# A change to a kernel

A Trainium2 kernel in raw Bass for eight cores. Each change is traced through the code before it is run; then its result is given, and at the end why.

## The inputs

From the reference program:

~~~python
kernel_name = 'mk_early_fusion_d1_tok_img256_r4_07d63d'
~~~

The reference program's inputs, by name, type and shape, before any split over the cores:

~~~text
x: float32 [8, 1, 1024, 64]
txt: float32 [8, 512, 64]
L0_tok_d_gamma_batched: float32 [1024, 1024]
L0_tok_Wq: float32 [64, 64]
L0_tok_bq: float32 [64]
L0_tok_Wk: float32 [64, 64]
L0_tok_bk: float32 [64]
L0_tok_Wv: float32 [64, 64]
L0_tok_bv: float32 [64]
L0_tok_Wo: float32 [64, 64]
L0_tok_bo: float32 [64]
L0_tok_prelu_a: float32 []
L0_attn_fw_norm: float32 [64]
L0_attn_fw_in_proj: float32 [256, 64]
L0_attn_fw_conv_w: float32 [128, 4]
L0_attn_fw_conv_b: float32 [128]
L0_attn_fw_x_proj: float32 [36, 128]
L0_attn_fw_dt_w: float32 [128, 4]
L0_attn_fw_dt_b: float32 [128]
L0_attn_fw_A_log: float32 [128, 16]
L0_attn_fw_D: float32 [128]
L0_attn_fw_out_proj: float32 [64, 128]
L0_attn_bw_norm: float32 [64]
L0_attn_bw_in_proj: float32 [256, 64]
L0_attn_bw_conv_w: float32 [128, 4]
L0_attn_bw_conv_b: float32 [128]
L0_attn_bw_x_proj: float32 [36, 128]
L0_attn_bw_dt_w: float32 [128, 4]
L0_attn_bw_dt_b: float32 [128]
L0_attn_bw_A_log: float32 [128, 16]
L0_attn_bw_D: float32 [128]
L0_attn_bw_out_proj: float32 [64, 128]
L0_ffn_attention_mask: float32 [8, 1, 1, 1024]
L0_ffn_wr: float32 [64, 1]
L0_ffn_br: float32 [1]
L0_ffn_w1: float32 [64, 256]
L0_ffn_b1: float32 [256]
L0_ffn_w2: float32 [256, 64]
L0_ffn_b2: float32 [64]
~~~

## The kernel

This version passes the check below. Parts that the changes do not touch are left out, as marked.

~~~python
from contextlib import ExitStack
import concourse.bass as bass
import concourse.mybir as mybir
from concourse.alu_op_type import AluOpType as ALU
F32 = mybir.dt.float32
BF16 = mybir.dt.bfloat16
ACT = mybir.ActivationFunctionType
AX_X = mybir.AxisListType.X
NCORES = 8
P = 128
DM = 64
TI, TX = 1024, 512
L = TI + TX
NT, NI = L // P, TI // P
DI = 128
NS = 16
RK = 4
CH = 512
NC = L // CH
TC = CH // P
HID = 4 * DM
KK = L // 2 - 1
EPS = 1e-5
TAPS = 4
UNITS = [(1, 2), (0, 0), (0, 1), (1, 1), (0, 2), (1, 0)]
NU = len(UNITS)
# ... lines 27 to 40 stand in the diff
def at_least(eng, sem, value):
    if value > 0:
        eng.wait_ge(sem, value)
def build(nc, T, out):
    with ExitStack() as ctx:
        def sb(name, shape, dt=F32):
            return ctx.enter_context(nc.sbuf_tensor(name, shape, dt))
        def sem(name):
            return ctx.enter_context(nc.semaphore(name))
        psum = ctx.enter_context(nc.psum_tensor("psum", [P, 8, 512], F32))
        bank = [psum[:, i, :] for i in range(8)]
        W = {}
        packs = {}
        for pname, pack in (("mix", PACK_MIX), ("ssm", PACK_SSM), ("ffn", PACK_FFN)):
            packs[pname] = sb(f"{pname}_weights", [P, width(pack)])
            o = 0
            for name, n in pack:
                W[name] = packs[pname][:, o:o + n]
                o += n
        ident = W["ident"]
# ... lines 61 to 68 stand in the diff
        q_ext = sb("q_ext", [P, TI])
        k_ext = sb("k_ext", [P, TI])
        v_all = sb("v_all", [P, NI, DM])
        mixed = sb("mixed", [P, 4, CH])
        r_t = sb("r_t", [P, 2, CH])
        y_bias = sb("y_bias", [P, TC, DM])
# ... lines 75 to 77 left out
        x_rms = sb("x_rms", [P, NC, TC, 2, DM])
        stat = sb("stat", [P, NC, 10, TC])
        S1, MEAN, VE, LOG, R0, NW, RSTD, VAR, RSTD2, R2 = range(10)
        x_pair = sb("x_pair", [P, L + 8])
        xc = sb("xc", [P, 2, L])
        sz = sb("sz", [P, 2, L])
# ... lines 84 to 107 stand in the diff
        stat3 = sb("stat3", [P, 10, NT])
        WT, Q = VAR, RSTD2
        row_sum = sb("row_sum", [P, 2, NT])
        threshold = sb("threshold", [P, NT])
        later = sb("later", [P, 1])
        ones_b = sb("ones_b", [P, P], BF16)
# ... lines 114 to 123 left out
        pick_done = sem("pick_filled")
        qk_mm, qk_copied = sem("qk_multiplied"), sem("qk_copied")
        v_mm = sem("v_multiplied")
        sc_mm, sc_mixed, ret_mm = sem("scores_multiplied"), sem("scores_mixed"), sem("retained_added")
# ... lines 128 to 131 left out
        xn_turned, xn_copied = sem("normed_turned"), sem("normed_copied")
        conv_mm, silu_done = sem("conv_multiplied"), sem("silu_done")
        raw_mm, rep_mm = sem("raw_delta_multiplied"), sem("bc_multiplied")
# ... lines 135 to 147 stand in the diff
        x_summed = sem("x_summed")
        turned3, xt_copied = sem("turned3"), sem("xl_turned_copied")
        row_mm, row_copied = sem("weight_row_multiplied"), sem("weight_row_copied")
# ... lines 151 to 157 left out
        def tiles(c):
            return slice(TC * c, TC * (c + 1))
        def cols(c):
            return slice(CH * c, CH * (c + 1))
# ... lines 162 to 183 stand in the diff
            other = c - 1 if d == 0 else c + 1
            return max(chunk_ready(x) for x in (c, other) if 0 <= x < NC)
        TURN_BANK = {0: 4, 1: 5, 2: 5}
# ... lines 187 to 193 stand in the diff
            sp.dma_start(packs["mix"][:, :], T["pack_mix"]).then_inc(mix_in, 16)
            for i in range(8):
                hh, s = i // 4, 2 * (i % 4)
# ... lines 197 to 213 stand in the diff
                    .then_inc(out_stored, 16)
            sp.wait_ge(out_stored, 32)
        @block.gpsimd
# ... lines 217 to 258 stand in the diff
            pool.wait_ge(x_summed, NC)
            pool.wait_ge(final, 5)
            g_.tensor_tensor(y_out[:, 0:TC, :], y_out[:, 0:TC, :], x_sum[:, 0:TC, :], ALU.add).then_inc(out_ready, 1)
        @block.scalar
        def _(act):
            a = nc.scalar
            act.dma_start(resid[:, NI:NT, :], T["txt"].rearrange("(t p) d -> p t d", p=P)).then_inc(txt_in, 16)
            act.dma_start(packs["ssm"][:, :], T["pack_ssm"]).then_inc(ssm_in, 16)
            act.dma_start(packs["ffn"][:, :], T["pack_ffn"]).then_inc(ffn_in, 16)
            nc.scalar.preload_act_table_set("natural_log_exp_and_others")
            for i in range(2):
                act.wait_ge(qk_mm, i + 1)
                a.activation(q_ext[:, cols(i)], bank[i][:, :], ACT.Copy)
                a.activation(k_ext[0:DM, cols(i)], bank[i][DM:P, :], ACT.Copy).then_inc(qk_copied, 1)
            act.wait_ge(v_mm, 1)
            a.activation(v_all[:, :, :], bank[2][:, :].rearrange("p (s d) -> p s d", s=NI), ACT.Copy).then_inc(qk_copied, 1)
            def retained(hh):
                act.wait_ge(ret_mm, NI * (hh + 1))
                a.activation(r_t[:, hh, :], bank[4 + hh][:, :], ACT.Copy).then_inc(ret_copied, 1)
            def roots(c):
                n = chunk_ready(c) - 1
                for k, (step, src) in enumerate(((6, VE), (13, R2))):
# ... lines 281 to 283 left out
                    a.activation(stat[:, c, R0, :], stat[:, c, LOG, :], ACT.Exp, scale=-0.5).then_inc(ln_exp, 1)
            def normed(c):
# ... lines 286 to 288 left out
                a.activation(x_pair[DM:P, 2 + CH * c:2 + CH * (c + 1)], bank[TURN_BANK[c]][DM:P, :], ACT.Copy).then_inc(xn_copied, 1)
            def silus(u):
                d, c = UNITS[u]
                act.wait_ge(conv_mm, 2 * u + 1)
                a.activation(xc[:, d, cols(c)], bank[CONV_BANK[u]][:, :], ACT.Silu, bias=W["conv_b"][:, d:d + 1]).then_inc(silu_done, 1)
                act.wait_ge(conv_mm, 2 * u + 2)
                a.activation(sz[:, d, cols(c)], bank[CONV_BANK[u] + 1][:, :], ACT.Silu).then_inc(silu_done, 1)
            def raw(u):
                d, _ = UNITS[u]
                act.wait_ge(raw_mm, u + 1)
# ... lines 299 to 337 stand in the diff
            retained(0)
            roots(0)
            retained(1)
# ... lines 341 to 345 left out
            for u in range(2, NU):
                silus(u)
            act.wait_ge(prep_v, 5)
# ... lines 349 to 356 stand in the diff
                a.activation(stat3[:, LOG, tiles(c)], stat3[:, VE, tiles(c)], ACT.Ln).then_inc(n3_log, 1)
                act.wait_ge(n3_log, m + 1)
                a.activation(stat3[:, R0, tiles(c)], stat3[:, LOG, tiles(c)], ACT.Exp, scale=-0.5).then_inc(n3_exp, 1)
            def turned(m):
                c = FINAL_ORDER[m]
                act.wait_ge(turned3, m + 1)
                for odd in range(2):
                    a.activation(xl_t[0:DM, cols(c)].rearrange("p (t o q) -> p t o q", o=2, q=P)[:, :, odd, :],
                                 SIDE[DM * odd:DM * (odd + 1), 0:2 * P].rearrange("p (t q) -> p t q", q=P),
                                 ACT.Copy).then_inc(xt_copied, 1)
            def weight_row(m):
# ... lines 368 to 387 stand in the diff
                    a.activation(hid[:, hg, cols(FINAL_ORDER[m])], bank[HID_BANKS[m] + hg][:, :], ACT.Gelu_apprx_tanh,
                                 bias=W["b_1"][:, hg:hg + 1]).then_inc(hid_done, 1)
            def ffn_out(m):
                c = FINAL_ORDER[m]
                act.wait_ge(ffn_mm, m + 1)
                for odd in range(2):
                    rows = slice(DM * odd, DM * (odd + 1))
# ... lines 395 to 414 left out
        def _(pe):
            t_ = nc.tensor
            def mm(o, lhsT, rhs, start=True, stop=True, **kw):
                return t_.matmul(o, lhsT, rhs, start=start, stop=stop, **kw)
# ... lines 419 to 421 left out
            for i in range(2):
                mm(bank[i][:, :], W["w_qk"], x_t[:, cols(i)]).then_inc(qk_mm, 1)
# ... lines 424 to 428 left out
            def score(j):
                hh, s = divmod(j, NI)
                at_least(pe, sc_mixed, j - 3)
                mm(bank[j % 4][:, :], k_ext[:, s * P:(s + 1) * P], q_ext[:, cols(hh)]).then_inc(sc_mm, 1)
            def retain(j):
                hh, s = divmod(j, NI)
                rows = slice(DM * (s % 2), DM * (s % 2) + DM)
                pe.wait_ge(sc_mixed, j + 1)
# ... lines 437 to 451 left out
            def conv(u):
# ... lines 453 to 456 left out
                at_least(pe, silu_done, 2 * max((w + 1 for w in range(u) if CONV_BANK[w] == CONV_BANK[u]), default=0))
                if 0 < CONV_BANK[u] + 1 < 4:
                    pe.wait_ge(sc_mixed, 2 * NI)
                mm(bank[CONV_BANK[u]][:, :], tap_w[:, d, 0, :], x_pair[:, o:o + CH], stop=False)
                mm(bank[CONV_BANK[u]][:, :], tap_w[:, d, 1, :], x_pair[:, o + 2:o + 2 + CH], start=False).then_inc(conv_mm, 1)
                mm(bank[CONV_BANK[u] + 1][:, :], gate_w[:, d, :], x_pair[:, at:at + CH]).then_inc(conv_mm, 1)
# ... lines 463 to 500 stand in the diff
                    if j % 2 == 0:
                        pe.wait_ge(gamma_in[j // 2], 16)
                    score(j)
# ... lines 504 to 518 left out
                if j == NI + 3:
                    mixer_out(0)
            mixer_out(1)
            turn(0)
            conv(1)
# ... lines 524 to 541 stand in the diff
                last.then_inc(turned3, 1)
            def router(m):
                pe.wait_ge(ffn_in, 16)
                pe.wait_ge(xt_copied, 2 * m + 2)
                mm(SIDE[:, :], W["w_r"], xl_t[:, cols(FINAL_ORDER[m])]).then_inc(row_mm, 1)
            def weight_columns(m):
                pe.wait_ge(row_copied, m + 1)
                for q in range(TC):
# ... lines 550 to 579 stand in the diff
                for hg in range(2):
                    mm(bank[HID_BANKS[m] + hg][:, :], W["w_1"][:, hg * P:(hg + 1) * P], xl_t[:, cols(FINAL_ORDER[m])])\
                        .then_inc(hid_mm, 1)
            def ffn_out(m):
                c = FINAL_ORDER[m]
                for hg in range(2):
                    pe.wait_ge(hid_done, 2 * m + hg + 1)
                    last = mm(bank[HID_BANKS[m]][:, :], W["w_2"][:, hg * P:(hg + 1) * P], hid[:, hg, cols(c)],
                              start=hg == 0, stop=hg == 1)
# ... lines 589 to 594 stand in the diff
            def ranks(k):
                j = COMPARE_ORDER[k]
                pe.wait_ge(compared, k + 1)
                for t in range(j, NT):
                    last = mm(bank[3][:, t:t + 1], higher[:, j, t * P:(t + 1) * P], ones_b[:, 0:1],
                              start=False, stop=k == NT - 1, skip_group_check=True)
# ... lines 601 to 622 left out
        def _(dve):
# ... lines 624 to 627 left out
            def mix(j):
# ... lines 629 to 632 left out
                v.tensor_tensor(mixed[:, j % 4, :], gamma[:, hh, s, :], bank[j % 4][:, :], ALU.mult).then_inc(sc_mixed, 1)
            def prelus(hh):
# ... lines 635 to 639 left out
                v.tensor_tensor(y_bias[:, :, :], y, bias, ALU.add).then_inc(prelu, 1)
                dve.wait_ge(prelu, n + 1)
                v.tensor_scalar(y_neg[:, :, :], y_bias[:, :, :], 0.0, W["slope"][:, 0:1], ALU.min, ALU.mult).then_inc(prelu, 1)
# ... lines 643 to 652 left out
            def norm(c):
# ... lines 654 to 676 left out
                for i, step in enumerate(steps):
# ... lines 678 to 680 left out
                    if i == 0 and c >= TI // CH:
                        dve.wait_ge(txt_in, 16)
                    if i == 6:
                        dve.wait_ge(ln_exp, 2 * n + 1)
                    if i == 14:
# ... lines 686 to 739 stand in the diff
                mix(j)
            dve.wait_ge(ssm_in, 16)
            for d in range(2):
                v.scalar_tensor_tensor(
                    tap_w[:, d, :, :],
                    W["in_x"][:, d * DI:(d + 1) * DI].rearrange("p (o c) -> p o c", o=1).to_broadcast([P, 2, DI]),
# ... lines 746 to 748 left out
                v.tensor_scalar(gate_w[:, d, :], W["in_z"][:, d * DI:(d + 1) * DI], W["norm"][:, d:d + 1], None,
                                ALU.mult).then_inc(prep_v, 1)
            dve.wait_ge(a_exp, 1)
            v.tensor_scalar(a_neg[:, :], a_neg[:, :], -1.0, None, ALU.mult).then_inc(prep_v, 1)
# ... lines 753 to 766 left out
            v.tensor_reduce(later[:, :], W["before"], AX_X, ALU.add).then_inc(thr, 1)
            dve.wait_ge(thr, 1)
            for j in range(NT):
                v.tensor_scalar(threshold[:, j:j + 1], later[:, :], -1.0, float(KK - (NT - 1 - j) * P),
                                ALU.mult, ALU.add).then_inc(thr, 1)
            v.memset(xl_t[DM:P, :], 1.0)
# ... lines 773 to 781 stand in the diff
                def st(k):
                    return stat3[:, k, tiles(c)]
                todo = [
                    lambda: v.tensor_reduce(st(S1), x, AX_X, ALU.add),
                    lambda: v.tensor_scalar(st(MEAN), st(S1), 1.0 / DM, None, ALU.mult),
                    lambda: v.tensor_tensor(y, x, over(st(MEAN), DM), ALU.subtract),
                    lambda: v.tensor_tensor(sq, y, y, ALU.mult),
                    lambda: v.tensor_reduce(st(VAR), sq, AX_X, ALU.add),
                    lambda: v.tensor_scalar(st(VE), st(VAR), 1.0 / DM, EPS, ALU.mult, ALU.add),
                    *newton(st, RSTD, VE),
                    lambda: v.tensor_tensor(y, y, over(st(RSTD), DM), ALU.mult),
                ]
                assert len(todo) == N3_OPS
                for i in steps:
                    at_least(dve, n3, N3_OPS * m + i)
                    if i == 0:
                        dve.wait_ge(added, max(k + 1 for k in range(NU) if UNITS[k][1] == c))
                    if i == 6:
                        dve.wait_ge(n3_exp, m + 1)
                    todo[i]().then_inc(n3, 1)
            def weight_column(m):
                dve.wait_ge(wcol_mm, m + 1)
                v.tensor_copy(stat3[:, WT, tiles(FINAL_ORDER[m])], SIDE[:, 0:TC]).then_inc(wcol_done, 1)
            def compare(j):
# ... lines 806 to 810 left out
                last = v.scalar_tensor_tensor(hi[:, lo:up], w_row[:, lo:up], w, W["before"], ALU.is_le, ALU.mult,
                                              accum_out=row_sum[:, 0, j:j + 1])
                if j < NT - 1:
                    last = v.tensor_scalar(hi[:, up:L], w_row[:, up:L], w, 0.0, ALU.is_le, ALU.add,
                                           accum_out=row_sum[:, 1, j:j + 1])
                last.then_inc(compared, 1)
            def last_gate():
                d, c = UNITS[NU - 1]
# ... lines 819 to 842 stand in the diff
            skip(NU - 1)
            last_gate()
# ... lines 845 to 858 left out
            dve.wait_ge(compared, NT)
            dve.wait_ge(thr, 1 + NT)
            q = st3(Q)
            v.tensor_tensor(q, row_sum[:, 0, :], threshold[:, :], ALU.add).then_inc(final, 1)
            dve.wait_ge(final, 1)
            v.tensor_tensor(q, q, row_sum[:, 1, :], ALU.add).then_inc(final, 1)
            dve.wait_ge(final, 2)
            dve.wait_ge(ranked, NT)
            v.tensor_tensor(q, bank[3][:, 0:NT], q, ALU.is_lt).then_inc(final, 1)
            dve.wait_ge(final, 3)
            v.tensor_tensor(q, q, st3(WT), ALU.mult).then_inc(final, 1)
            dve.wait_ge(final, 4)
            dve.wait_ge(y_turned, NC)
            for k, (lo, up) in enumerate(((0, 8), (8, NT))):
                v.tensor_tensor(y_out[:, lo:up, :], bank[4 + k][:, 0:(up - lo) * DM].rearrange("p (t d) -> p t d", d=DM),
                                over(q[:, lo:up], DM), ALU.mult).then_inc(final, 1)
            dve.wait_ge(final, 6)
            dve.wait_ge(x_summed, NC)
            v.tensor_tensor(y_out[:, TC:NT, :], y_out[:, TC:NT, :], x_sum[:, TC:NT, :], ALU.add).then_inc(final, 1)
def pack(layout, arrays):
    import numpy as np
    parts = []
# ... lines 881 to 883 left out
    return np.ascontiguousarray(np.concatenate(parts, axis=1))
def layouts(I):
# ... lines 886 to 890 left out
    def both(n):
        return [np.asarray(I[f"L0_attn_{d}_{n}"]) for d in ("fw", "bw")]
    def side(arrays):
        return np.concatenate(arrays, axis=1)
    def down(*arrays):
        return np.concatenate(arrays, axis=0)
# ... lines 897 to 903 stand in the diff
    A["w_o2"] = down(tok("Wo"), tok("Wo"))
    A["b_o"] = np.repeat(tok("bo")[None], P, axis=0)
    A["slope"] = np.repeat(tok("prelu_a").reshape(1, 1), P, axis=0)
    A["ident"] = eye
    A["in_x"] = side([down(w[0:DI].T, w[0:DI].T) for w in both("in_proj")])
    none = np.zeros((DM, DI), np.float32)
    A["in_z"] = side([down(none, w[DI:].T) if d == 0 else down(w[DI:].T, none) for d, w in enumerate(both("in_proj"))])
    taps = [w.T if d == 0 else w.T[::-1] for d, w in enumerate(both("conv_w"))]
# ... lines 912 to 925 stand in the diff
    A["b_2"] = col(np.concatenate([ffn("b2"), ffn("b2")]))
    A["w_r"] = np.repeat(down(ffn("wr"), ffn("br")[None]), P, axis=1)
    A["before"] = np.triu(np.ones((P, P), np.float32), 1)
    return {"pack_mix": pack(PACK_MIX, A), "pack_ssm": pack(PACK_SSM, A), "pack_ffn": pack(PACK_FFN, A)}
def kernel(**inputs):
# ... lines 931 to 938 left out
    T = {n: nc.dram_tensor(f"in_{n}", a.shape, F32, kind="ExternalInput").ap() for n, a in maps[0].items()}
# ... lines 940 to 944 left out
~~~

## The check

Each version is built for the chip and then run in the instruction-level simulator with its race detector on. The run must end, and the outputs must be finite and agree with the reference within bounds. A version can fail by a data race, a semaphore race, a deadlock, NaN or inf, wrong values, a read of memory that it has not written, or a refusal by the build. The simulator fills memory that was never written with NaN and refuses most reads of bytes that still belong to an earlier tile.

## Change 1, to the kernel above

~~~diff
--- before.py
+++ after.py
@@ -27,14 +27,11 @@
 NORM_ORDER = [2, 0, 1]
 FINAL_ORDER = [1, 2, 0]
 HID_BANKS, EARLY_RANKS = [0, 2, 0], 2
-GS = 4
-GC = 2
-NG = NS // GS
-SEG = CH + 1
+TPC, NSTRIP, PAIRS = 16, 4, 8
 PACK_MIX = [("w_qk", 2 * DM), ("w_v", DM), ("w_o2", DM), ("b_o", DM), ("slope", 1), ("ident", P)]
-PACK_SSM = [("in_x", 2 * DI), ("conv_w", 2 * 2 * DI), ("norm", 2), ("in_z", 2 * DI), ("bc_rep", 2 * 96),
-            ("xp_dt", 2 * DI), ("dt_w", 2 * DI), ("out_w", 2 * DM), ("a_log", 2 * NS), ("conv_b", 2),
-            ("dt_b", 2), ("skip_d", 2), ("fold", 32), ("part_mask", 2)]
+PACK_SSM = [("in_x", 2 * DI), ("conv_w", 2 * 2 * DI), ("norm", 2), ("in_z", 2 * DI), ("bc", 2 * 2 * NS),
+            ("xp_dt", 2 * DI), ("dt_w", 2 * DI), ("out_w", 2 * DM), ("a_log", 2 * TPC), ("conv_b", 2),
+            ("dt_b", 2), ("skip_d", 2), ("fold", 32), ("gather", 4 * 32)]
 PACK_FFN = [("w_1", HID), ("b_1", 2), ("w_2", 2 * P), ("b_2", 1), ("w_r", P), ("before", P)]
 def width(pack):
     return sum(n for _, n in pack)
@@ -61,8 +58,9 @@
         tap_w = sb("tap_w", [P, 2, 2, DI])
         gate_w = sb("gate_w", [P, 2, DI])
         delta_w = sb("delta_w", [DI, 2, DI])
-        a_neg = sb("a_neg", [DI, 2 * NS])
-        pick = sb("pick", [96, 2 * NS, P], BF16)
+        a_neg = sb("a_neg", [P, 2 * TPC])
+        pick = sb("pick", [P, 32, NS])
+        bc_w = sb("bc_w", [P, 2, 2, P])
         resid = sb("resid", [P, NT, DM])
         x_t = sb("x_t", [P, TI])
         gamma = sb("gamma", [P, 2, NI, CH])
@@ -84,24 +82,22 @@
         delta = sb("delta", [P, 2, CH])
         soft = sb("soft", [P, CH])
         du = sb("du", [P, 2, CH])
-        parts = sb("parts", [96, 2, CH], BF16)
-        high = sb("high", [96, 2, CH], BF16)
-        rest = sb("rest", [96, CH])
-        states = sb("states", [P, 3, 2, GS * SEG + 1])
-        decay, drive, h = (states[:, i, :, :] for i in range(3))
-        carry = sb("carry", [P, 2, NS])
-        c_all, y_part = (gamma[:, i, :, :].rearrange("p (s k) t -> p s k t", s=2) for i in range(2))
+        b_all = sb("b_all", [P, 2, CH])
+        c_all = sb("c_all", [P, 2, CH])
+        states = sb("states", [P, (TPC + 6) * CH])
+        h_back, drive = states[:, 0:TPC * CH], states[:, TPC * CH:(TPC + 6) * CH]
+        h = [gamma[:, :, :, :].rearrange("p h s t -> p (h s) t"),
+             h_back.rearrange("p (k t) -> p k t", k=TPC)]
+        drive = drive.rearrange("p (s i t) -> p s i t", s=3, i=2)
+        y_part = sb("y_part", [P, 4, 2, CH])
         y_gate = sb("y_gate", [P, CH])
-        c_row = sb("c_row", [2 * NS, 2, CH])
-        c_dram = nc.dram_tensor("c_rows", (NU, NS, CH), F32, kind="Internal").ap()
         def carve(flat, *sizes):
             at = [sum(sizes[:i]) for i in range(len(sizes))]
             return [flat[:, o:o + n] for o, n in zip(at, sizes)]
         hid, y_t = carve(gamma[:, :, :, :].rearrange("p h s t -> p (h s t)"), 2 * L, L // 2)
         w_row, xl_t = x_pair[:, 0:L], mixed[:, :, :].rearrange("p r t -> p (r t)")[:, 0:L]
         hid = hid.rearrange("p (g t) -> p g t", g=2)
-        higher, = carve(states[:, :, :, :].rearrange("p b s t -> p (b s t)"), NT * L // 2)
-        higher = higher.bitcast(BF16).rearrange("p (j t) -> p j t", j=NT)
+        higher = states[:, 0:NT * L // 2].bitcast(BF16).rearrange("p (j t) -> p j t", j=NT)
         xl, sq3 = (b[:, :, :, :].rearrange("p c t d -> p (c t) d") for b in (x_mid, x_sq))
         x_sum, y_out = (b.rearrange("p (t d) -> p t d", t=NT) for b in
                         carve(x_rms[:, :, :, :, :].rearrange("p c t a d -> p (c t a d)"), *[NT * DM] * 2))
@@ -135,13 +131,10 @@
         abs_done, relu_done = sem("abs_done"), sem("relu_done")
         sexp_done, slog_done = sem("soft_exp_done"), sem("soft_log_done")
         delta_done, du_done = sem("delta_done"), sem("du_done")
-        part1, rest_done, part2, parts_done = sem("part1"), sem("rest_done"), sem("part2"), sem("parts_done")
-        c_row_done, c_stored = sem("c_row_copied"), sem("c_row_stored")
-        c_in = [sem(f"c_in{i}") for i in range(2)]
-        b_mm, c_mm, c_copied = sem("b_spread"), sem("c_spread"), sem("c_copied")
+        b_copied, c_copied, c_mm = sem("b_copied"), sem("c_copied"), sem("c_multiplied")
+        dl_mm, du_mm = sem("delta_spread"), sem("du_spread")
         decay_done, drive_done = sem("decay_done"), sem("drive_done")
-        carry_in, scanned, carry_out = sem("carry_in"), sem("scanned"), sem("carry_out")
-        part_done, state_added = sem("c_product"), sem("state_added")
+        scanned, part_done, state_added = sem("scanned"), sem("c_product"), sem("state_added")
         skip_done, gated, out_mm, added = sem("skip_added"), sem("gated"), sem("out_multiplied"), sem("out_added")
         n3 = sem("norm3_step")
         n3_log, n3_exp = sem("norm3_log"), sem("norm3_exp")
@@ -162,22 +155,12 @@
         def over(ap, n):
             t = ap.shape[1]
             return ap.rearrange("p (t o) -> p t o", o=1).to_broadcast([P, t, n])
-        def seg_data(buf, slot):
-            return buf[:, slot, 1:1 + GS * SEG].rearrange("p (k t) -> p k t", k=GS)[:, :, 0:CH]
-        def seg_set(buf, slot, d):
-            o = 0 if d == 0 else SEG
-            if d == 0:
-                return buf[:, slot, 0:GS * SEG].rearrange("p (k t) -> p k t", k=GS)[:, :, 0:1]
-            return buf[:, slot, 1:1 + GS * SEG].rearrange("p (k t) -> p k t", k=GS)[:, :, CH:CH + 1]
-        def seg_end(buf, slot, d):
-            o = CH - 1 if d == 0 else 0
-            return buf[:, slot, 1:1 + GS * SEG].rearrange("p (k t) -> p k t", k=GS)[:, :, o:o + 1]
-        def seg_all(buf, slot, d):
-            if d == 0:
-                return buf[:, slot, 0:GS * SEG]
-            return buf[:, slot, GS * SEG:0:-1]
-        def group(u, g):
-            return NG * u + g
+        def pair(u, j):
+            return PAIRS * u + j
+        def unit_before(u):
+            d, c = UNITS[u]
+            before = c - 1 if d == 0 else c + 1
+            return UNITS.index((d, before)) if 0 <= before < NC else None
         def chunk_ready(c):
             return NORM_ORDER.index(c) + 1
         def needs(d, c):
@@ -187,7 +170,8 @@
         CONV_BANK = [6, 0, 2, 4, 6, 0]
         COMPARE_ORDER = [*range(TC, NT), *range(TC)]
         PRELU_OPS, LN_OPS, N3_OPS = 3, 20, 11
-        B_BANK, C_BANK, Y_BANK, SIDE = 0, bank[4], 5, bank[7]
+        DL_BANK, DU_BANK, Y_BANK, SIDE = 0, 4, bank[6], bank[7]
+        LAST_OUT = bank[5]
         @block.sync
         def _(sp):
             sp.dma_start(x_t[0:DM, :], T["x_t"]).then_inc(x_in, 16)
@@ -197,17 +181,6 @@
                 sp.dma_start(gamma[:, hh, s:s + 2, :],
                              T["gamma_t"][s * P:(s + 2) * P, cols(hh)].rearrange("(s p) t -> p s t", p=P))\
                     .then_inc(gamma_in[i], 16)
-            for u in range(NU):
-                sp.wait_ge(c_row_done, u + 1)
-                sp.dma_start(c_dram[u], c_row[NS:2 * NS, u % 2, :]).then_inc(c_stored, 16)
-                sp.wait_ge(c_stored, 16 * (u + 1))
-                for g in range(NG):
-                    G = group(u, g)
-                    at_least(sp, part_done, 2 * (G - 1))
-                    if G == 0:
-                        sp.wait_ge(sc_mixed, 2 * NI)
-                    rows = c_dram[u, GS * g + GC:GS * (g + 1), :].rearrange("(o k) t -> o k t", o=1)
-                    sp.dma_start(c_all[:, G % 2, GC:GS, :], rows.to_broadcast([P, GS - GC, CH])).then_inc(c_in[G % 2], 16)
             for lo, up, ready, value in ((TC, NT, final, 7), (0, TC, out_ready, 1)):
                 sp.wait_ge(ready, value)
                 sp.dma_start(out[lo * P:up * P, :].rearrange("(t p) d -> p t d", p=P), y_out[:, lo:up, :])\
@@ -217,42 +190,41 @@
         def _(pool):
             g_ = nc.gpsimd
             g_.memset(x_pair[:, :], 0.0)
-            g_.memset(decay[:, :, ::SEG], 0.0)
-            g_.memset(carry[:, :, :], 0.0)
             g_.memset(zero_b[:, :], 0.0)
             g_.memset(ones_b[:, :], 1.0).then_inc(pool_fills, 1)
-            def split(u):
-                pool.wait_ge(rest_done, u + 1)
-                g_.tensor_tensor(high[:, u % 2, :], rest[:, :], W["part_mask"][0:96, 1:2].to_broadcast([96, CH]),
-                                 ALU.mult).then_inc(part2, 1)
-                pool.wait_ge(part2, u + 1)
-                at_least(pool, c_mm, NG * GC * (u - 1))
-                at_least(pool, b_mm, NS * (u - 1))
-                g_.tensor_tensor(parts[:, u % 2, :], rest[:, :], high[:, u % 2, :], ALU.subtract).then_inc(parts_done, 1)
-            def c_product(u, g):
-                G = group(u, g)
-                pool.wait_ge(scanned, G + 1)
-                for i in range(2):
-                    two = slice(2 * i, 2 * i + 2)
-                    if i == 0:
-                        pool.wait_ge(c_copied, GC * (G + 1))
-                    else:
-                        pool.wait_ge(c_in[G % 2], 16 * (G // 2 + 1))
-                    at_least(pool, state_added, GS * (G - 2) + 2 * i + 2)
-                    g_.tensor_tensor(y_part[:, G % 2, two, :], seg_data(h, G % 2)[:, two, :], c_all[:, G % 2, two, :],
-                                     ALU.mult).then_inc(part_done, 1)
+            def finish_delta(u):
+                pool.wait_ge(slog_done, u + 1)
+                pool.wait_ge(relu_done, u + 1)
+                g_.tensor_tensor(delta[:, u % 2, :], delta[:, u % 2, :], soft[:, :], ALU.add).then_inc(delta_done, 1)
+            def delta_x(u):
+                d, c = UNITS[u]
+                pool.wait_ge(delta_done, u + 1)
+                pool.wait_ge(silu_done, 2 * u + 1)
+                at_least(pool, du_mm, 2 * pair(u - 1, 0))
+                g_.tensor_tensor(du[:, u % 2, :], delta[:, u % 2, :], xc[:, d, cols(c)], ALU.mult).then_inc(du_done, 1)
+            def c_product(u, j):
+                J, (d, _) = pair(u, j), UNITS[u]
+                pool.wait_ge(scanned, 2 * J + 2)
+                pool.wait_ge(c_copied, u + 1)
+                at_least(pool, state_added, 2 * (J - 3))
+                g_.tensor_tensor(y_part[:, J % 4, :, :], h[d][:, 2 * j:2 * j + 2, :],
+                                 c_all[:, u % 2, :].rearrange("p (o t) -> p o t", o=1).to_broadcast([P, 2, CH]),
+                                 ALU.mult).then_inc(part_done, 1)
             def gate(u):
                 d, c = UNITS[u]
                 pool.wait_ge(skip_done, u + 1)
                 g_.tensor_tensor(y_gate[:, :], y_gate[:, :], sz[:, d, cols(c)], ALU.mult).then_inc(gated, 1)
-            split(0)
+            finish_delta(0)
+            delta_x(0)
             for u in range(NU):
-                for g in range(NG):
-                    c_product(u, g)
-                    if g == 1 and u + 1 < NU:
-                        split(u + 1)
-                    if g == 2 and u > 0:
+                for j in range(PAIRS):
+                    c_product(u, j)
+                    if j == 2 and u + 1 < NU:
+                        finish_delta(u + 1)
+                    if j == 3 and u > 0:
                         gate(u - 1)
+                    if j == 4 and u + 1 < NU:
+                        delta_x(u + 1)
             for m, c in enumerate(FINAL_ORDER):
                 pool.wait_ge(n3, N3_OPS * (m + 1))
                 g_.tensor_tensor(x_sum[:, tiles(c), :], resid[:, tiles(c), :], xl[:, tiles(c), :], ALU.add).then_inc(x_summed, 1)
@@ -299,39 +271,40 @@
                 at_least(act, delta_done, u)
                 a.activation(soft[:, :], SIDE[:, :], ACT.Abs, bias=W["dt_b"][:, d:d + 1]).then_inc(abs_done, 1)
                 at_least(act, du_done, u - 1)
+                at_least(act, dl_mm, 2 * pair(u - 1, 0))
                 a.activation(delta[:, u % 2, :], SIDE[:, :], ACT.Relu, bias=W["dt_b"][:, d:d + 1]).then_inc(relu_done, 1)
             def softplus(u):
                 act.wait_ge(abs_done, u + 1)
                 a.activation(soft[:, :], soft[:, :], ACT.Exp, scale=-1.0).then_inc(sexp_done, 1)
                 act.wait_ge(sexp_done, u + 1)
                 a.activation(soft[:, :], soft[:, :], ACT.Ln, bias=1.0).then_inc(slog_done, 1)
-            def first_part(u):
+            def b_copy(u):
                 act.wait_ge(rep_mm, u + 1)
-                at_least(act, parts_done, u - 1)
-                at_least(act, c_stored, 16 * (u - 1))
-                a.activation(c_row[:, u % 2, :], SIDE[0:2 * NS, :], ACT.Copy).then_inc(c_row_done, 1)
-                a.activation(high[:, u % 2, :], SIDE[0:96, :], ACT.Copy, scale=W["part_mask"][0:96, 0:1]).then_inc(part1, 1)
-            def decays(u, g):
-                G, (d, _) = group(u, g), UNITS[u]
-                if g == 0:
-                    act.wait_ge(delta_done, u + 1)
-                at_least(act, scanned, G - 1)
-                for k in range(GS):
-                    n = GS * g + k
-                    a.activation(seg_data(decay, G % 2)[:, k, :], delta[:, u % 2, :], ACT.Exp,
-                                 scale=a_neg[:, d * NS + n:d * NS + n + 1]).then_inc(decay_done, 1)
-            def c_copies(u, g):
-                G = group(u, g)
-                at_least(act, part_done, 2 * (G - 2) + 1)
-                for k in range(GC):
-                    act.wait_ge(c_mm, GC * G + k + 1)
-                    a.activation(c_all[:, G % 2, k, :], C_BANK[:, :], ACT.Copy).then_inc(c_copied, 1)
+                at_least(act, drive_done, pair(u - 1, 0))
+                a.activation(b_all[:, u % 2, :], SIDE[:, :], ACT.Copy).then_inc(b_copied, 1)
+            def c_copy(u):
+                act.wait_ge(c_mm, u + 1)
+                at_least(act, part_done, pair(u - 1, 0))
+                a.activation(c_all[:, u % 2, :], SIDE[:, :], ACT.Copy).then_inc(c_copied, 1)
+            def decays(J):
+                u, j = divmod(J, PAIRS)
+                d, _ = UNITS[u]
+                for i in range(2):
+                    act.wait_ge(dl_mm, 2 * J + i + 1)
+                    o, n = bank[DL_BANK + 2 * (J % 2) + i], d * TPC + 2 * j + i
+                    a.activation(o[:, :], o[:, :], ACT.Exp, scale=a_neg[:, n:n + 1]).then_inc(decay_done, 1)
             act.wait_ge(pool_fills, 1)
             roots(2)
             normed(2)
             act.wait_ge(ssm_in, 16)
-            a.activation(pick[:, :, :], W["fold"][0:96, :].rearrange("p (m o) -> p m o", o=1).to_broadcast([96, 2 * NS, P]),
+            a.activation(pick[:, :, :], W["fold"].rearrange("p (m o) -> p m o", o=1).to_broadcast([P, 32, NS]),
                          ACT.Copy).then_inc(pick_done, 1)
+            for d in range(2):
+                for k in range(2):
+                    o = (2 * d + k) * NS
+                    a.activation(bc_w[:, d, k, :].rearrange("p (o n) -> p o n", o=8),
+                                 W["bc"][:, o:o + NS].rearrange("p (o n) -> p o n", o=1).to_broadcast([P, 8, NS]),
+                                 ACT.Copy).then_inc(pick_done, 1)
             a.activation(a_neg[:, :], W["a_log"], ACT.Exp).then_inc(a_exp, 1)
             act.wait_ge(prep_mm, 1)
             a.activation(delta_w[:, :, :], bank[7][:, 0:2 * DI].rearrange("p (d c) -> p d c", d=2), ACT.Copy).then_inc(prep_a, 1)
@@ -349,8 +322,10 @@
             nc.scalar.preload_act_table_set("natural_log_exp_and_others")
             raw(0)
             softplus(0)
-            first_part(0)
-            decays(0, 0)
+            b_copy(0)
+            c_copy(0)
+            decays(0)
+            decays(1)
             def root3(m):
                 c = FINAL_ORDER[m]
                 act.wait_ge(n3, N3_OPS * m + 6)
@@ -368,20 +343,20 @@
                 act.wait_ge(row_mm, m + 1)
                 a.activation(w_row[:, cols(FINAL_ORDER[m])], SIDE[:, :], ACT.Copy).then_inc(row_copied, 1)
             for u in range(NU):
-                for g in range(NG):
-                    if u == NU - 1 and g == 3:
+                for j in range(PAIRS):
+                    if u == NU - 1 and j == 6:
                         root3(0)
-                    if g + 1 < NG:
-                        decays(u, g + 1)
-                    elif u + 1 < NU:
-                        decays(u + 1, 0)
-                    c_copies(u, g)
+                    if pair(u, j) + 2 < NU * PAIRS:
+                        decays(pair(u, j) + 2)
                     if u + 1 < NU:
-                        if g == 0:
+                        if j == 0:
                             raw(u + 1)
+                        if j == 1:
                             softplus(u + 1)
-                        if g == 1:
-                            first_part(u + 1)
+                        if j == 2:
+                            b_copy(u + 1)
+                        if j == 3:
+                            c_copy(u + 1)
             def hidden(m):
                 for hg in range(2):
                     act.wait_ge(hid_mm, 2 * m + hg + 1)
@@ -463,38 +438,53 @@
             def raw_delta(u):
                 d, c = UNITS[u]
                 pe.wait_ge(silu_done, 2 * u + 1)
-                at_least(pe, rest_done, u)
+                at_least(pe, c_copied, u)
+                at_least(pe, added, u - 1)
                 mm(SIDE[:, :], delta_w[:, d, :], xc[:, d, cols(c)]).then_inc(raw_mm, 1)
-            def rep(u):
+            def b_rows(u):
                 d, c = UNITS[u]
                 pe.wait_ge(relu_done, u + 1)
-                mm(SIDE[0:96, :], W["bc_rep"][:, d * 96:(d + 1) * 96], xc[:, d, cols(c)]).then_inc(rep_mm, 1)
+                mm(SIDE[:, :], bc_w[:, d, 0, :], xc[:, d, cols(c)]).then_inc(rep_mm, 1)
+            def c_rows(u):
+                d, c = UNITS[u]
+                pe.wait_ge(b_copied, u + 1)
+                mm(SIDE[:, :], bc_w[:, d, 1, :], xc[:, d, cols(c)]).then_inc(c_mm, 1)
             def project(u):
                 d, _ = UNITS[u]
                 pe.wait_ge(gated, u + 1)
-                o = bank[Y_BANK + u % 2]
+                if u < NU - 1:
+                    pe.wait_ge(c_copied, min(u + 3, NU))
+                    o = SIDE
+                else:
+                    pe.wait_ge(drive_done, NU * PAIRS)
+                    o = LAST_OUT
                 for i in range(TC):
                     last = mm(o[:, i * DM:(i + 1) * DM], y_gate[:, i * P:(i + 1) * P], W["out_w"][:, d * DM:(d + 1) * DM])
                 last.then_inc(out_mm, 1)
-            def spread_b(i):
-                u, n = divmod(i, NS)
-                if n == 0:
-                    pe.wait_ge(parts_done, u + 1)
-                at_least(pe, drive_done, i // 2 - 1)
-                mm(bank[B_BANK + i % 4][:, :], pick[:, n, :], parts[:, u % 2, :]).then_inc(b_mm, 1)
-            def spread_c(G, k):
-                u, n = divmod(GS * G + k, NS)
-                at_least(pe, c_copied, GC * G + k)
-                mm(C_BANK[:, :], pick[:, NS + n, :], parts[:, u % 2, :]).then_inc(c_mm, 1)
-            def add_state(i):
-                u, n = divmod(i, NS)
-                G = i // GS
-                if n == 0:
-                    at_least(pe, added, u - 1)
-                if i % 2 == 0:
-                    pe.wait_ge(part_done, i // 2 + 1)
-                mm(bank[Y_BANK + u % 2][:, :], ident, y_part[:, G % 2, i % GS, :], start=n == 0, stop=n == NS - 1)\
-                    .then_inc(state_added, 1)
+            def strip(J, i):
+                return (2 * J + i) % NSTRIP
+            def spread(o, J, i, data):
+                k = 2 * (J % PAIRS) + i
+                rows = slice(32 * strip(J, i), 32 * strip(J, i) + 32)
+                kk = k // NSTRIP
+                return mm(o[:, :], pick[rows, 8 * kk:8 * kk + 8, :].rearrange("p m n -> p (m n)"), data[rows, :])
+            def spread_delta(J, i):
+                u = J // PAIRS
+                pe.wait_ge(delta_done, u + 1)
+                at_least(pe, scanned, 2 * (J - 2) + i + 1)
+                spread(bank[DL_BANK + 2 * (J % 2) + i], J, i, delta[:, u % 2, :]).then_inc(dl_mm, 1)
+            def spread_du(J, i):
+                u = J // PAIRS
+                pe.wait_ge(du_done, u + 1)
+                at_least(pe, drive_done, J)
+                spread(bank[DU_BANK + i], J, i, du[:, u % 2, :]).then_inc(du_mm, 1)
+            def add_state(J, i):
+                u, j = divmod(J, PAIRS)
+                kk, s = (2 * j + i) // NSTRIP, strip(J, i)
+                at_least(pe, skip_done, u)
+                pe.wait_ge(part_done, J + 1)
+                mm(Y_BANK[32 * s:32 * s + 32, :], W["gather"][:, 32 * kk:32 * kk + 32], y_part[:, J % 4, i, :],
+                   start=kk == 0, stop=kk == 3).then_inc(state_added, 1)
             LAST = 2 * NI + 2
             for j in range(LAST):
                 if j < 2 * NI:
@@ -524,18 +514,26 @@
             turn(1)
             for u in range(2, NU):
                 conv(u)
+            pe.wait_ge(pick_done, 5)
             pe.wait_ge(silu_done, 2 * 5)
             raw_delta(0)
-            rep(0)
-            pe.wait_ge(pick_done, 1)
+            b_rows(0)
+            c_rows(0)
             pe.wait_ge(silu_done, 2 * NU)
-            for i in range(4):
-                spread_b(i)
+            for i in range(2):
+                spread_delta(0, i)
+            for i in range(2):
+                spread_du(0, i)
+            for i in range(2):
+                spread_delta(1, i)
+            for J in (1, 2):
+                for i in range(2):
+                    spread_du(J, i)
             def turn3(m):
                 c = FINAL_ORDER[m]
                 pe.wait_ge(n3, N3_OPS * (m + 1))
                 at_least(pe, wcol_done, m)
-                pe.wait_ge(rest_done, NU)
+                pe.wait_ge(added, NU - 1)
                 for q in range(2):
                     t = TC * c + 2 * q
                     last = t_.transpose(SIDE[:, q * P:(q + 1) * P], xl[:, t:t + 2, :].rearrange("p t d -> p (t d)"), ident)
@@ -550,30 +548,33 @@
                     t = TC * FINAL_ORDER[m] + q
                     last = t_.transpose(SIDE[:, q:q + P], w_row[:, t * P:(t + 1) * P], ident)
                 last.then_inc(wcol_mm, 1)
-            LAG = 7
-            for i in range(NU * NS + LAG):
-                if i < NU * NS:
-                    u, n = divmod(i, NS)
-                    if n % GS % 2 == 0:
-                        spread_c(i // GS, n % GS // 2)
-                    if i + 4 < NU * NS:
-                        spread_b(i + 4)
-                    if n == 0 and u + 1 < NU:
+            END = NU * PAIRS
+            for J in range(END):
+                u, j = divmod(J, PAIRS)
+                if J + 2 < END:
+                    for i in range(2):
+                        spread_delta(J + 2, i)
+                        if J + 3 < END:
+                            spread_du(J + 3, i)
+                if J % 2 == 0 and J > 0:
+                    for k in (J - 2, J - 1):
+                        for i in range(2):
+                            add_state(k, i)
+                if u + 1 < NU:
+                    if j == 0:
                         raw_delta(u + 1)
-                    if n == 4 and u + 1 < NU:
-                        rep(u + 1)
-                    if n == 2 and u > 1:
-                        project(u - 2)
-                if i == NU * NS + 2:
-                    turn3(0)
-                if i == NU * NS + 3:
-                    project(NU - 2)
-                if i == NU * NS + 4:
-                    router(0)
-                if i == NU * NS + 6:
-                    weight_columns(0)
-                if i >= LAG:
-                    add_state(i - LAG)
+                    if j == 1:
+                        b_rows(u + 1)
+                    if j == 2:
+                        c_rows(u + 1)
+                if j == 5 and u > 0:
+                    project(u - 1)
+            for k in (END - 2, END - 1):
+                for i in range(2):
+                    add_state(k, i)
+            turn3(0)
+            router(0)
+            weight_columns(0)
             def hidden(m):
                 at_least(pe, y_t_done, m - 1)
                 at_least(pe, hid_done, 2 * (m - 1))
@@ -589,6 +590,7 @@
                 last.then_inc(ffn_mm, 1)
             def turn_out(m):
                 pe.wait_ge(y_t_done, m + 1)
+                pe.wait_ge(added, NU)
                 for t in range(TC * FINAL_ORDER[m], TC * (FINAL_ORDER[m] + 1), 2):
                     last = t_.transpose(bank[4 + t // 8][:, t % 8 * DM:(t % 8 + 2) * DM], y_t[:, t * DM:(t + 2) * DM], ident)
                 last.then_inc(y_turned, 1)
@@ -686,54 +688,40 @@
                         dve.wait_ge(ln_exp, 2 * n + 2)
                     step().then_inc(ln, 1)
                     yield i
-            def finish_delta(u):
-                dve.wait_ge(slog_done, u + 1)
-                dve.wait_ge(relu_done, u + 1)
-                v.tensor_tensor(delta[:, u % 2, :], delta[:, u % 2, :], soft[:, :], ALU.add).then_inc(delta_done, 1)
-            def delta_x(u):
+            def products(J):
+                u = J // PAIRS
+                dve.wait_ge(b_copied, u + 1)
+                dve.wait_ge(du_mm, 2 * J + 2)
+                at_least(dve, scanned, 2 * (J - 2))
+                v.tensor_tensor(drive[:, J % 3, :, :], psum[:, DU_BANK:DU_BANK + 2, :],
+                                b_all[:, u % 2, :].rearrange("p (o t) -> p o t", o=1).to_broadcast([P, 2, CH]),
+                                ALU.mult).then_inc(drive_done, 1)
+            def scans(J):
+                u, j = divmod(J, PAIRS)
                 d, c = UNITS[u]
-                dve.wait_ge(delta_done, u + 1)
-                dve.wait_ge(silu_done, 2 * u + 1)
-                v.tensor_tensor(du[:, u % 2, :], delta[:, u % 2, :], xc[:, d, cols(c)], ALU.mult).then_inc(du_done, 1)
-            def less_first(u):
-                dve.wait_ge(part1, u + 1)
-                at_least(dve, parts_done, u)
-                v.tensor_tensor(rest[:, :], SIDE[0:96, :], high[:, u % 2, :], ALU.subtract).then_inc(rest_done, 1)
-            def products(u, g):
-                G = group(u, g)
-                for i in range(GS // 2):
-                    dve.wait_ge(du_done, u + 1)
-                    dve.wait_ge(b_mm, GS * G + 2 * i + 2)
-                    v.tensor_tensor(seg_data(drive, G % 2)[:, 2 * i:2 * i + 2, :],
-                                    du[:, u % 2, :].rearrange("p (o t) -> p o t", o=1).to_broadcast([P, 2, CH]),
-                                    psum[:, B_BANK + 2 * i:B_BANK + 2 * i + 2, :], ALU.mult).then_inc(drive_done, 1)
-            def scan(u, g):
-                G, (d, c) = group(u, g), UNITS[u]
-                before = c - 1 if d == 0 else c + 1
-                if 0 <= before < NC:
-                    dve.wait_ge(carry_out, group(UNITS.index((d, before)), g) + 1)
-                left = carry[:, d, GS * g:GS * (g + 1)].rearrange("p (k o) -> p k o", o=1)
-                v.tensor_copy(seg_set(drive, G % 2, d), left).then_inc(carry_in, 1)
-                dve.wait_ge(carry_in, G + 1)
-                dve.wait_ge(drive_done, GS // 2 * (G + 1))
-                dve.wait_ge(decay_done, GS * (G + 1))
-                at_least(dve, part_done, 2 * (G - 1))
-                v.tensor_tensor_scan(seg_all(h, G % 2, d), seg_all(decay, G % 2, d), seg_all(drive, G % 2, d),
-                                     0.0, ALU.mult, ALU.add).then_inc(scanned, 1)
-                dve.wait_ge(scanned, G + 1)
-                v.tensor_copy(left, seg_end(h, G % 2, d)).then_inc(carry_out, 1)
+                before = unit_before(u)
+                way, end = (slice(None), CH - 1) if d == 0 else (slice(None, None, -1), 0)
+                for i in range(2):
+                    o = h[d][:, 2 * j + i, :]
+                    if before is not None:
+                        dve.wait_ge(scanned, 2 * pair(before, j) + i + 1)
+                        dve.wait_ge(part_done, pair(before, j) + 1)
+                    dve.wait_ge(drive_done, J + 1)
+                    dve.wait_ge(decay_done, 2 * J + i + 1)
+                    v.tensor_tensor_scan(o[:, way], bank[DL_BANK + 2 * (J % 2) + i][:, way], drive[:, J % 3, i, way],
+                                         0.0 if before is None else o[:, end:end + 1], ALU.mult, ALU.add).then_inc(scanned, 1)
             def skip(u):
                 d, c = UNITS[u]
-                dve.wait_ge(state_added, NS * (u + 1))
+                dve.wait_ge(state_added, TPC * (u + 1))
                 at_least(dve, out_mm, u)
-                v.scalar_tensor_tensor(y_gate[:, :], xc[:, d, cols(c)], W["skip_d"][:, d:d + 1], bank[Y_BANK + u % 2][:, :],
+                v.scalar_tensor_tensor(y_gate[:, :], xc[:, d, cols(c)], W["skip_d"][:, d:d + 1], Y_BANK[:, :],
                                        ALU.mult, ALU.add).then_inc(skip_done, 1)
             def add_out(u):
                 _, c = UNITS[u]
                 dve.wait_ge(out_mm, u + 1)
                 at_least(dve, added, u)
-                x = resid[:, tiles(c), :]
-                v.tensor_tensor(x, x, bank[Y_BANK + u % 2][:, 0:TC * DM].rearrange("p (t d) -> p t d", t=TC), ALU.add).then_inc(added, 1)
+                x, o = resid[:, tiles(c), :], SIDE if u < NU - 1 else LAST_OUT
+                v.tensor_tensor(x, x, o[:, 0:TC * DM].rearrange("p (t d) -> p t d", t=TC), ALU.add).then_inc(added, 1)
             for _ in norm(2):
                 pass
             for j in range(3):
@@ -773,9 +761,6 @@
             dve.wait_ge(ln, LN_OPS * NC)
             dve.wait_ge(pool_fills, 1)
             dve.wait_ge(prep_v, 5)
-            finish_delta(0)
-            delta_x(0)
-            less_first(0)
             def norm3(m, steps):
                 c = FINAL_ORDER[m]
                 x, y, sq = resid[:, tiles(c), :], xl[:, tiles(c), :], sq3[:, tiles(c), :]
@@ -819,24 +804,21 @@
                 dve.wait_ge(skip_done, NU)
                 v.tensor_tensor(y_gate[:, :], y_gate[:, :], sz[:, d, cols(c)], ALU.mult).then_inc(gated, 1)
             BEFORE_ROOT, AFTER_ROOT = range(6), range(6, N3_OPS)
-            for u in range(NU):
-                for g in range(NG):
-                    products(u, g)
-                    if g == 2 and u + 1 < NU:
-                        less_first(u + 1)
-                    if g == 2 and u > 0:
-                        skip(u - 1)
-                    if u == NU - 1 and g == 3:
-                        norm3(0, AFTER_ROOT)
-                    scan(u, g)
-                    if g == 0 and u > 1:
-                        add_out(u - 2)
-                    if g == 1 and u + 1 < NU:
-                        finish_delta(u + 1)
-                        delta_x(u + 1)
-                    if u == NU - 1 and g == 1:
-                        norm3(0, BEFORE_ROOT)
-            add_out(NU - 2)
+            END = NU * PAIRS
+            products(0)
+            for J in range(END):
+                u, j = divmod(J, PAIRS)
+                if J + 1 < END:
+                    products(J + 1)
+                if u == NU - 1 and j == 7:
+                    norm3(0, AFTER_ROOT)
+                scans(J)
+                if u > 0 and j == 2:
+                    skip(u - 1)
+                if u > 0 and j == 6:
+                    add_out(u - 1)
+                if u == NU - 1 and j == 5:
+                    norm3(0, BEFORE_ROOT)
             norm3(1, BEFORE_ROOT)
             weight_column(0)
             norm3(1, AFTER_ROOT)
@@ -897,7 +879,7 @@
     def col(a):
         return a.reshape(-1, 1)
     eye = np.eye(P, dtype=np.float32)
-    rows = np.arange(96)
+    rows = np.arange(P)
     A = {}
     A["w_qk"] = down(side([tok("Wq"), tok("Wk")]), side([tok("bq")[None], tok("bk")[None]]))
     A["w_v"] = down(tok("Wv"), tok("bv")[None])
@@ -912,14 +894,14 @@
     A["conv_w"] = side([down(np.repeat(t[2 * p][None], DM, axis=0), np.repeat(t[2 * p + 1][None], DM, axis=0))
                         for t in taps for p in range(2)])
     A["norm"] = side([down(col(w), col(w)) for w in both("norm")])
-    A["bc_rep"] = side([side([w[RK:].T] * 3) for w in both("x_proj")])
+    A["bc"] = side([w[RK:].T for w in both("x_proj")])
     A["xp_dt"] = side([w[0:RK] for w in both("x_proj")])
     A["dt_w"] = side([w.T for w in both("dt_w")])
     A["out_w"] = side([w.T for w in both("out_proj")])
-    A["a_log"] = side(both("A_log"))
+    A["a_log"] = side([a.reshape(NSTRIP, 4, 8, NS).transpose(2, 3, 1, 0).reshape(P, TPC) for a in both("A_log")])
     A["conv_b"], A["dt_b"], A["skip_d"] = (side([col(w) for w in both(n)]) for n in ("conv_b", "dt_b", "D"))
     A["fold"] = (rows[:, None] % 32 == np.arange(32)[None]).astype(np.float32)
-    A["part_mask"] = np.stack([rows >= 32, rows >= 64], axis=1).astype(np.float32)
+    A["gather"] = (np.arange(4 * 32)[None] % 32 == 8 * (np.arange(4 * 32)[None] // 32) + rows[:, None] // NS).astype(np.float32)
     A["w_1"] = ffn("w1")
     A["b_1"] = ffn("b1").reshape(2, P).T
     A["w_2"] = side([w for half in ffn("w2").reshape(2, P, DM) for w in (half, half)])
~~~

### Trace

1. Hunks in order.
 - Constants: strips and pairs replace groups. `PACK_SSM` gains `bc` and `gather`, and loses `bc_rep` and `part_mask`.
 - Buffers: `pick`, `bc_w`, `b_all`, `c_all`, `states`, `y_part`; `h[0]` lies in `gamma`, `h[1]` in `states`.
 - Semaphores: the part, carry and DRAM ones go; `b_copied`, `dl_mm` and `du_mm` come.
 - Banks: `DL_BANK` 0-3, `DU_BANK` 4-5, `Y_BANK` 6, `SIDE` 7, `LAST_OUT` 5.
 - SP: the C-row DRAM traffic goes.
 - Pool: `finish_delta`, `delta_x`, `c_product`.
 - ACT: `b_copy`, `c_copy`, and `decays` in place in PSUM.
 - PE: `raw_delta`, `b_rows`, `c_rows`, `project`, `spread_*`, `add_state`, and a new loop.
 - DVE: `products`, `scans`, `skip`, `add_out`, and a new loop.
 - Host: `bc`, `a_log`, `gather`.

2. Space. Removed bytes per partition: `pick` 8192, `parts`, `high` and `rest` 6144, `states` 49272, `carry` 128, `c_row` 4096, together 67832. Added: `pick` and `bc_w` 4096, `b_all` and `c_all` 8192, `states` 45056, `y_part` 16384, together 73728. The packs shrink by 8 bytes, so growth is 5888. Summing the printed tensors, with the three at lines 75-77 taken at their used shapes, gives about 211750 against about 208 KiB, before `zero_b`, whose size is left out. Tight, but no overflow is shown.

3. Layout. Tile k = 2j+i covers channels 32*(k%4) + 8*(k//4) + m. `spread` takes K = 32 rows at `32*strip`, and `pick` holds p%32 == m, so output row 16m+n receives channel m. `a_log` transposed to (m, n, kk, strip) gives column 4kk+strip = k. `gather` column 32kk+r is 1 where r = 8kk + p//16. `bc_w` column 16m+n is B or C row n. All four agree.

4. Operand legality. `products` and `scans` each read one PSUM tensor and one SBUF tensor; the PSUM page of the Trainium skill allows VectorE at most one tensor input from PSUM. `c_product` on Pool reads only SBUF. `decays` writes fp32 to PSUM. Does `start=kk == 0` in `add_state` wipe another strip? The skill says `first_mm` clears bits per bank × quadrant; each strip has its own quadrant of bank 6, so it does not.

5. Startup of unit 0. PE: `raw_delta(0)`, `b_rows(0)` after `relu_done` 1, `c_rows(0)` after `b_copied` 1. ACT serves `raw`, `softplus`, `b_copy`, `c_copy` in that order. Pool gives `delta_done` 1 and `du_done` 1. PE then spreads delta J = 0, 1 and du J = 0, 1, 2; `spread_du(2)` waits `drive_done` 2, supplied by `products(1)`, which precedes `scans(0)` on DVE and waits `b_copied` 1 and `du_mm` 4. This moves.

6. Ring reuse. `drive[:, J % 3]`: `products(3)` waits `scanned` 2, which covers J = 0. `y_part[:, J % 4]`: `c_product(4)` waits `state_added` 2, which covers J = 0. DL banks: `spread_delta(2, 0)` waits `scanned` 1, the reader of bank 0. `du` and `delta` halves wait `du_mm` or `dl_mm` 2*pair(u-1, 0), that is, all spreads of unit u-2. These close.

7. In-place state. `scans` overwrites `h[d]` of the previous chunk after `part_done` `pair(before, j) + 1`, so the Pool has read it. Its initial value comes from the same row after `scanned`. For J = 8, unit (0, 0) has no predecessor and starts from 0.0.

8. `SIDE` is now shared by raw delta, B, C and the output projection. `raw_delta(u)` gained `at_least(pe, c_copied, u)` and `at_least(pe, added, u - 1)`. Who supplies `added`? Only `add_out` increments it in the printed code, once per unit, after `dve.wait_ge(out_mm, u + 1)`. `out_mm` comes from `project`, on PE.

9. Run of the PE loop.
 - Unit 0, J = 0: `raw_delta(1)` waits `c_copied` 1 and `added` 0, so no wait on the latter. At J = 1, 2: `b_rows(1)`, `c_rows(1)`. At J = 5, `if j == 5 and u > 0` is false, so nothing is projected in unit 0.
 - Unit 1, J = 8, j = 0: delta J = 10 and du J = 11 are spread, then `add_state` runs for J = 6 and 7, then `raw_delta(2)`. Its call has u = 2, so `wait_ge(added, 1)`.
 - `added` 1 is `add_out(0)`, placed on DVE at u = 1, j == 6 (J = 14), waiting `out_mm` 1.
 - `out_mm` 1 is `project(0)`, issued on PE at u = 1, j == 5 (J = 13), behind `raw_delta(2)` on the same queue.

10. Can anything break that cycle? `project` is called in the loop only with u-1, so unit 0 is projected nowhere before J = 13. The tensor-engine page lets PE pull only weight loads ahead; matmuls stay in program order, and the wait itself sits in the instruction stream. `at_least` skips only values not above 0, and 2 - 1 = 1. The left-out lines could hide another increment of `added`, but `norm3` waits `max(k + 1 for k in range(NU) ...)` on it, which fits exactly one increment per unit. The passing version likewise counts it per unit in `at_least(dve, added, u)`.

11. How far the others get. DVE `skip(0)` at J = 10 has `state_added` 16 from J = 0..7, so it passes, and Pool can gate unit 0. PE stays at `raw_delta(2)`. `spread_delta(11)` never comes, so `decays(11)` on ACT, which waits `dl_mm` 23, stops, and `scans(11)` stops. DVE therefore never reaches J = 14, and even there it would lack `out_mm` 1. All compute queues end up waiting.

12. Remaining places. `project(0)` would wait `c_copied` 3, which needs `c_rows(2)`, issued at J = 10 behind the same stuck wait; it gives no other way in. `higher` reuses `states` only after `skip(NU - 1)` waits `state_added` 96. `hid` reuses `gamma` only after PE has passed `part_done` 48.

13. Weighing. The layout, the rings and the banks before J = 8 close. The wait for `added` 1 in `raw_delta(2)` precedes on the PE queue the only matmuls that can lead to it, on every schedule. No certain fault is met earlier; the tight space sum is the only competitor. The forecast is a deadlock.

Verdict before the run: it deadlocks (chance of passing: 3 in 100).

### Result

The version deadlocked.

~~~text
DeadlockException: Deadlock detected!
simulate(): machine quiescent with 9 timeline(s) still parked — deadlock:
  Core 0: DVE waits for PE, PE waits for DVE.
  Core 0: DVE is stuck at I-2316 (EventSemaphore, just before kernel.py:696): du_spread (Sem148) is 24 and must be >= 26. PE I-1070 (Matmult, kernel.py:393) would add 1, but comes 4 instructions after I-1064, where PE is stuck; 71 more instructions would add to it.
  Core 0: PE is stuck at I-1064 (Matmult, kernel.py:393): out_added (Sem157) is 0 and must be >= 1. DVE I-2355 (TensorTensor, kernel.py:724) would add 1, but comes 24 instructions after I-2316, where DVE is stuck; 5 more instructions would add to it.
  Core 0: SP is stuck at I-63 (DMACopy, kernel.py:186): final_step (Sem175) is 0 and must be >= 7. DVE I-2968 (TensorTensor, kernel.py:844) would add 1, but comes 383 instructions after I-2316, where DVE is stuck; 6 more instructions would add to it.
  Core 0: PL is stuck at I-125 (EventSemaphore, just before kernel.py:198): soft_log_done (Sem141) is 2 and must be >= 3. ACT I-486 (Activation, kernel.py:280) would add 1, but comes 7 instructions after I-474, where ACT is stuck; 3 more instructions would add to it.
  Core 0: ACT is stuck at I-474 (EventSemaphore, just before kernel.py:272): raw_delta_multiplied (Sem136) is 2 and must be >= 3. PE I-1064 (Matmult, kernel.py:393) would add 1, but PE is stuck at it; 3 more instructions would add to it.
~~~

## Trying a fix

Step 9 found it: PE I-1064 is `raw_delta(2)`, needing `out_added` 1 ahead of `project(0)`; DVE's `du_spread` 24 against 26 is the missing `spread_du(12)`. At `raw_delta(u)`, `project(u - 3)` is the last projection issued into `SIDE`, so the exact count is `u - 2`.

~~~diff
--- before.py
+++ after.py
@@ -440,5 +440,5 @@
                 pe.wait_ge(silu_done, 2 * u + 1)
                 at_least(pe, c_copied, u)
-                at_least(pe, added, u - 1)
+                at_least(pe, added, u - 2)
                 mm(SIDE[:, :], delta_w[:, d, :], xc[:, d, cols(c)]).then_inc(raw_mm, 1)
             def b_rows(u):
~~~

`raw_delta(2)` now needs no `added`; `raw_delta(3)` needs 1, supplied through `project(0)` at J = 13 and `add_out(0)` at J = 14. Each later wait likewise covers the last read of `SIDE`, so no overwrite opens. The other ring waits close over the unit boundaries. The tail, with its reuse of `states` and banks 0 to 5, was never reached and partly rests on left-out lines; that is the main remaining risk. Chance of passing: 85 in 100.

The patched version passed the check.

The run confirms that with `u - 2` the cycle is gone and that the tail behind it, which rested partly on left-out lines, passes; the patched version was not run on a chip. The patch cures the fault. It gives up nothing of the change: for u from 3 on, the count still covers the last projection issued into `SIDE` before `raw_delta(u)`. The printed code shows no other place to mend.

## Why change 1 failed

A queue cannot pass a wait whose increment depends on its own later instruction; the rule follows from the code's in-order queues. Before the change, `raw_delta` waited only for `silu_done` and `rest_done`, and `project` wrote `bank[Y_BANK + u % 2]`, so `SIDE` held no projection to be released. A chip would hang too: the tensor-engine page of the Trainium skill lets only weight loads go ahead, and matmuls start in program order.

The trace in hindsight. The forecast was right. Steps 8 to 10 decided it. Step 11 is right that DVE never reaches J = 14, but it names wrong stops. DVE does not reach `scans(11)`: it is held just before, in `products(12)`. ACT does not reach `decays(11)`: it is held one trip earlier, in `raw(2)`, which waits `raw_mm` 3. "Pool can gate unit 0" is false too: Pool calls `gate(0)` at `j == 3` of unit 1, behind `finish_delta(2)` at `j == 2`, which waits `slog_done` 3. Step 11's "All compute queues end up waiting" is borne out. Step 2 rested on sizes at left-out lines; the build reached simulation, so the space doubt is settled. The patched version changes one line only, so the layout and ring claims of steps 3 to 7 hold up in the check.

To carry over. When a bank gains a second user and a matmul gains a wait for its release, number the trips at which the same queue issues the work leading to that count, and check it comes earlier.
